# A change to a kernel

A Trainium2 kernel in Tile. Each change is traced through the code before it is run; then its result is given, and at the end why.

## The inputs

The reference program's inputs, by name, type and shape:

~~~text
x: float32 [128, 128, 256]
adj: int32 [128, 128, 128]
L0_gnn_W: float32 [256, 256]
L0_gnn_a_src: float32 [4, 64]
L0_gnn_a_dst: float32 [4, 64]
L1_gnn_weight: float32 [3, 256, 256]
L1_gnn_w_ih: float32 [768, 256]
L1_gnn_w_hh: float32 [768, 256]
L1_gnn_b_ih: float32 [768]
L1_gnn_b_hh: float32 [768]
L2_gnn_adj: float32 [1]
L2_gnn_weight: float32 [4, 256, 256]
L2_gnn_bias: float32 [256]
L3_gnn_W: float32 [256, 256]
L3_gnn_a: float32 [1, 512]
~~~

## The kernel

This version passes the check below.

~~~python
from contextlib import ExitStack
import concourse.bass as bass
import concourse.tile as tile
from concourse import mybir
from concourse.bass import ts
from concourse.masks import make_identity
from concourse._compat import with_exitstack
F32 = mybir.dt.float32
BF16 = mybir.dt.bfloat16
I32 = mybir.dt.int32
AF = mybir.ActivationFunctionType
ALU = mybir.AluOpType
AX = mybir.AxisListType
P = 128
N = 128
D = 256
C = D // P
H, F = 4, 64
L = 3
R = 4
Q = 32
G = 4
GATES, OTHERS = 4, 4
EPS = 1e-5
SLOPE = 0.2
NEG = -1e30
SEL = {"r": 0, "z": 1, "nh": 2, "ni": 2}
TERMS = {"r": {"h0", "h1", "a0", "a1"}, "z": {"h0", "h1", "a0", "a1"}, "nh": {"h0", "h1"}, "ni": {"a0", "a1"}}
AHEAD, BEHIND = 1, 1
STEPS = """
tttttttttttttttttttttttttttttttttttttttttttttttttttttttttttttttttttttttttttttttttttttttttttttttttttt
ttttttttttttttttttttlllhhhhhhhhhhhhhhhhhhhhhhhhhhhhhhhhhhhhhhhhhhhhhhhhhhhhhhhhhhhhhhhhhhhhhhhhhhhhh
hhhhhhhhhhhhhhhhhhhhhhhhhhhhhhhhhhhhhhhhhhhbbbbbbbbbbbbbbbbbbbbbbbbbbbbbbbbbbbbbbbbbbbbbbbbbbbbbbbbb
bbbbbbbbbbbbbbbbbbbbbbbbbbbbbbbbbbbbbbbbbbbbbbbbbbbbbbbbbbbbbbbbbbbbbbbbbbbbbbbbbbbbbbbbbbbbbbbbbbbb
bbbbbbbbbbbbbbbbbbbbbbbbbbbbbbbbbbbbbbbbbbbm
"""
LETTERS = {"b": ("b", 0), "h": ("h", 1), "l": ("l", 1), "m": ("l", 0), "t": ("t", -1)}
ORDER = [LETTERS[s] for s in STEPS if s in LETTERS]
@with_exitstack
def kernel_body(ctx: ExitStack, tc: tile.TileContext, a: dict, out: bass.AP):
    nc = tc.nc
    x, adj = a["x"], a["adj"]
    B = x.shape[0]
    NG = B // G
    cp = ctx.enter_context(tc.tile_pool(name="const", bufs=1))
    sp = ctx.enter_context(tc.tile_pool(name="work", bufs=1))
    dp = ctx.enter_context(tc.tile_pool(name="scratch", bufs=2, space=bass.MemoryType.DRAM))
    pp = ctx.enter_context(tc.tile_pool(name="psum", bufs=1, space=bass.MemoryType.PSUM))
    def bank(*shape, tag="ps"):
        t = pp.tile([P, 512], F32, tag=tag, name=tag, bufs=GATES if tag == "gate" else OTHERS)
        n = 1
        for s in shape:
            n *= s
        if len(shape) == 1:
            return t[:, :n]
        names = "abcd"[: len(shape)]
        sizes = {k: s for k, s in zip(names[1:], shape[1:])}
        return t[:, :n].rearrange(f"p ({' '.join(names)}) -> p {' '.join(names)}", **sizes)
    def matmul(ps, lhsT, rhs, start=True, stop=True):
        nc.tensor.matmul(ps, lhsT, rhs, start=start, stop=stop)
    def transpose(ps, src):
        nc.tensor.transpose(ps, src, ident)
    ident = cp.tile([P, P], F32, tag="ident", name="ident")
    make_identity(nc, ident)
    neghalf = cp.tile([P, G], F32, tag="neghalf", name="neghalf")
    nc.gpsimd.memset(neghalf, -0.5)
    negone = cp.tile([P, 1], F32, tag="negone", name="negone")
    nc.gpsimd.memset(negone, -1.0)
    unmet = cp.tile([P, NG], F32, tag="unmet", name="unmet")
    def squares(t, src):
        for b in range(P // Q):
            nc.sync.dma_start(
                t[ts(b, Q)].rearrange("r (i s) -> r i s", s=Q),
                src.rearrange("(i r) m -> r i m", r=Q)[:, :, ts(b, Q)],
            )
    def load_adj(st):
        st["adj"] = sp.tile([P, G, N], I32, tag="adj", name=f"adj_{st['g']}", bufs=5)
        nc.sync.dma_start(st["adj"], adj[st["graphs"]].rearrange("g n m -> n g m"))
    def load_rows(st):
        st["x0"] = sp.tile([P, G, D], F32, tag="x0", name=f"x0_{st['g']}")
        nc.sync.dma_start(st["x0"], x[st["graphs"]].rearrange("g n d -> n g d"))
    def load_x_squares(st):
        st["x0s"] = sp.tile([P, C, G * N], F32, tag="x0s", name=f"x0s_{st['g']}")
        for c in range(C):
            squares(st["x0s"][:, c, :], x[st["graphs"]].rearrange("g n d -> (g n) d")[:, ts(c, P)])
    def load_adj_squares(st):
        st["adj_s"] = sp.tile([P, G * N], I32, tag="adj_s", name=f"adj_s_{st['g']}")
        squares(st["adj_s"], adj[st["graphs"]].rearrange("g n m -> (g n) m"))
    def loads(st):
        for load in (load_x_squares, load_adj, load_rows, load_adj_squares):
            if st["g"] != 0 or load is load_adj_squares:
                load(st)
            yield
    def state(g):
        return {"g": g, "graphs": slice(g * G, (g + 1) * G), "relations": 1, "first": g == 0, "last": g == NG - 1}
    states = {0: state(0)}
    w0 = cp.tile([P, C, D + 2 * H], F32, tag="w0", name="w0")
    nc.sync.dma_start(w0[:, :, :D], a["L0_gnn_W"].rearrange("(c p) o -> p c o", p=P))
    vec = sp.tile([P, 4, D], F32, tag="y", name="vec", bufs=2)
    nc.sync.dma_start(vec[:, 0, :], a["L0_gnn_a_src"].rearrange("h f -> (h f)").partition_broadcast(P))
    nc.sync.dma_start(vec[:, 1, :], a["L0_gnn_a_dst"].rearrange("h f -> (h f)").partition_broadcast(P))
    load_x_squares(states[0])
    load_adj(states[0])
    w1 = []
    for l, tag in enumerate(("hr", "xb", "x3T")):
        w1.append(sp.tile([P, C, D], F32, tag=tag, name=f"w1_{l}"))
        nc.sync.dma_start(w1[l], a["L1_gnn_weight"][l].rearrange("(c p) o -> p c o", p=P))
    wih = []
    for e, tag in enumerate(("wh3", "x2")):
        wih.append(sp.tile([P, 3 * D], F32, tag=tag, name=f"wih_{e}"))
        nc.sync.dma_start(wih[e], a["L1_gnn_w_ih"][e * P : (e + 1) * P, :])
    load_rows(states[0])
    whh = cp.tile([P, C, 3 * D], F32, tag="whh", name="whh")
    nc.sync.dma_start(whh, a["L1_gnn_w_hh"].rearrange("(c p) o -> p c o", p=P))
    bih = cp.tile([P, 3 * C], F32, tag="bih", name="bih")
    nc.sync.dma_start(bih, a["L1_gnn_b_ih"])
    bhh = cp.tile([P, 3 * C], F32, tag="bhh", name="bhh")
    nc.sync.dma_start(bhh, a["L1_gnn_b_hh"])
    w3 = cp.tile([P, C, D + 2], F32, tag="w3", name="w3")
    nc.sync.dma_start(w3[:, :, :D], a["L3_gnn_W"].rearrange("(c p) o -> p c o", p=P))
    nc.sync.dma_start(vec[:, 2, :], a["L3_gnn_a"][0, :D].partition_broadcast(P))
    nc.sync.dma_start(vec[:, 3, :], a["L3_gnn_a"][0, D:].partition_broadcast(P))
    w2 = cp.tile([P, C, D], F32, tag="w2", name="w2")
    def load_w2(t, r):
        nc.sync.dma_start(t, a["L2_gnn_weight"][r].rearrange("(c p) o -> p c o", p=P))
        return t
    load_w2(w2, 0)
    b2 = cp.tile([P, D], F32, tag="b2", name="b2")
    nc.sync.dma_start(b2, a["L2_gnn_bias"].partition_broadcast(P))
    for i in range(4):
        for c in range(C):
            w, nh = (w0, H) if i < 2 else (w3, 1)
            prod = sp.tile([P, D], F32, tag="n", name=f"prod_{c}_{i}", bufs=2)
            nc.vector.tensor_mul(prod, w[:, c, :D], vec[:, i, :])
            lo = D + i % 2 * nh
            nc.vector.tensor_reduce(w[:, c, lo : lo + nh], prod.rearrange("p (h f) -> p h f", h=nh), AX.X, ALU.add)
    identb = cp.tile([P, P], BF16, tag="identb", name="identb")
    nc.vector.tensor_copy(identb, ident)
    picks = {}
    for S in (G * H, G):
        one = sp.tile([3 * S, S], F32, tag="pick", name=f"one_{S}", bufs=2)
        nc.vector.tensor_add(one, ident[: 3 * S, :S], ident[: 3 * S, S : 2 * S])
        nc.vector.tensor_add(one, one, ident[: 3 * S, 2 * S : 3 * S])
        picks[S] = cp.tile([3 * S, S, P], BF16, tag=f"pick{S}", name=f"pick_{S}")
        nc.vector.tensor_copy(picks[S], one.unsqueeze(2).to_broadcast([3 * S, S, P]))
    bhalf = cp.tile([P, 2 * C], F32, tag="bhalf", name="bhalf")
    nc.vector.tensor_add(bhalf, bih[:, : 2 * C], bhh[:, : 2 * C])
    nc.vector.tensor_scalar(bhalf, bhalf, 0.5, None, ALU.mult)
    bhn = cp.tile([P, C], F32, tag="bhn", name="bhn")
    nc.vector.tensor_scalar(bhn, bhh[:, 2 * C :], 0.5, None, ALU.mult)
    wc = cp.tile([P, L, C, 3 * D], F32, tag="wc", name="wc")
    def fold_weights():
        for l in range(L):
            w1T = sp.tile([P, C, D], F32, tag="agT", name=f"w1T_{l}", bufs=4)
            for e in range(C):
                ps = bank(C, P)
                for c in range(C):
                    transpose(ps[:, c, :], w1[l][:, c, ts(e, P)])
                nc.scalar.copy(w1T[:, e, :].rearrange("p (c d) -> p c d", c=C), ps)
            for c in range(C):
                for lo, hi in ((0, 512), (512, 3 * D)):
                    ps = bank(hi - lo)
                    for e in range(C):
                        matmul(ps, w1T[:, e, ts(c, P)], wih[e][:, lo:hi], start=e == 0, stop=e == C - 1)
                    nc.vector.tensor_copy(wc[:, l, c, lo:hi], ps)
    def to_dram(name, *parts):
        d = dp.tile([sum(part.shape[1] for part in parts) * P, P], F32, tag="turn", name=f"d_{name}", bufs=4)
        lo = 0
        for part in parts:
            hi = lo + part.shape[1] * P
            nc.sync.dma_start(d[lo:hi].rearrange("(k p) m -> p k m", p=P), part)
            lo = hi
        return d
    def from_dram(name, d):
        t = sp.tile([P, d.shape[0]], F32, tag="sq", name=f"sq_{name}", bufs=4)
        squares(t, d)
        return t
    def turn_rows(st, x, tag, name, bufs, by_pe):
        if by_pe:
            yield
            yield
            t = sp.tile([P, C, G * N], F32, tag=tag, name=name, bufs=bufs)
            for c in range(C):
                ps = bank(G, N)
                for g in range(G):
                    transpose(ps[:, g, :], x[:, g, ts(c, P)])
                nc.scalar.copy(t[:, c, :].rearrange("p (g n) -> p g n", g=G), ps)
        else:
            d = to_dram(name, *(x[:, :, ts(c, P)] for c in range(C)))
            yield
            s = from_dram(name, d)
            yield
            t = sp.tile([P, C, G * N], F32, tag=tag, name=name, bufs=bufs)
            nc.vector.transpose(t.rearrange("p c m -> p (c m)"), s)
        st[tag] = t
        yield
    def layernorm(y, st, name, bufs=1):
        g0 = st["g"]
        sums = sp.tile([P, G, 6], F32, tag="st", name=f"st_{name}_{g0}", bufs=2)
        mv = sp.tile([P, G, 2], F32, tag="mv", name=f"mv_{name}_{g0}", bufs=2)
        rs = sp.tile([P, G], F32, tag="rs", name=f"rs_{name}_{g0}", bufs=2)
        mr = sp.tile([P, G], F32, tag="mr", name=f"mr_{name}_{g0}", bufs=2)
        def half(k):
            for g in range(k, k + 2):
                nc.vector.bn_stats(sums[:, g, :], y[:, g, :])
        def rest():
            for g in range(G):
                nc.vector.bn_aggr(mv[:, g, :], sums[:, g, :])
            nc.vector.tensor_scalar(rs, mv[:, :, 1], EPS, None, ALU.add)
            nc.gpsimd.tensor_tensor(rs, rs, neghalf[:, :G], ALU.pow)
            yield
            nc.vector.scalar_tensor_tensor(mr, mv[:, :, 0], -1.0, rs, ALU.mult, ALU.mult)
            yield
            o = sp.tile([P, G, D], F32, tag=name, name=f"{name}_{g0}", bufs=bufs)
            for g in range(G):
                nc.scalar.activation(
                    o[:, g, :], y[:, g, :], AF.Identity, bias=mr[:, g : g + 1], scale=rs[:, g : g + 1]
                )
                if g % 2:
                    yield
            st[name] = o
        return half, rest
    def residual_elu_norm(y, xin, st, name, layer, bufs=1):
        g0 = st["g"]
        half, rest = layernorm(y, st, name, bufs)
        halves = [slice(k, k + 2) for k in range(0, G, 2)]
        ts_ = []
        for s in halves:
            t = sp.tile([P, 2, D], F32, tag="elu", name=f"elu_{layer}_{g0}_{s.start}", bufs=2)
            ts_.append(t)
            nc.vector.tensor_scalar(t, y[:, s], 0.0, None, ALU.min)
            yield
            nc.scalar.activation(t, t, AF.Exp)
            yield
        for s, t in zip(halves, ts_):
            nc.vector.scalar_tensor_tensor(t, y[:, s], 0.0, t, ALU.max, ALU.add)
            nc.vector.scalar_tensor_tensor(y[:, s], t, -1.0, xin[:, s], ALU.add, ALU.add)
            yield
            half(s.start)
            yield
        yield from rest()
    def softmax_unscaled(em, nm, den, cols):
        nc.vector.scalar_tensor_tensor(em, em, SLOPE, em, ALU.mult, ALU.max)
        nc.vector.tensor_reduce(nm[:, cols], em, AX.X, ALU.max, negate=True)
        yield
        for r, i in enumerate(range(cols.start, cols.stop)):
            nc.scalar.activation(
                em[:, r, :], em[:, r, :], AF.Exp, bias=nm[:, i : i + 1], accum_out=den[:, i : i + 1]
            )
            if r % 4 == 3:
                yield
    def as_rows(st, cols, name):
        h = cols.shape[2]
        t = sp.tile([P, 3, G, h], BF16, tag="split", name=f"split_{name}", bufs=2)
        r = sp.tile([P, G, h], F32, tag="rest", name=f"rest_{name}", bufs=2)
        nc.vector.tensor_copy(t[:, 0], cols)
        nc.vector.tensor_sub(r, cols, t[:, 0])
        nc.vector.tensor_copy(t[:, 1], r)
        nc.vector.tensor_sub(t[:, 2], r, t[:, 1])
        yield
        k = 3 * G * h
        ps = pp.tile([P, 1024], BF16, tag="ps", name="psb", bufs=OTHERS)[:k, :N]
        nc.tensor.transpose(ps, t.rearrange("p k g h -> p (k g h)"), identb)
        yield
        st["rows"] = sp.tile([k, N], BF16, tag="rows", name=f"rows_{name}", bufs=2)
        nc.scalar.copy(st["rows"], ps)
        yield
    def absent(adj_t, name):
        nbias = sp.tile([P, G, N], F32, tag="nbias", name=f"nbias_{name}", bufs=2)
        nc.vector.tensor_scalar(nbias, adj_t, 0.0, NEG, ALU.is_le, ALU.mult)
        return nbias
    def head(st):
        g0, adj_t = st["g"], st["adj"]
        by_pe = st["first"]
        xT = sp.tile([P, C, G * N], F32, tag="x0T", name=f"x0T_{g0}")
        nc.vector.transpose(xT.rearrange("p c m -> p (c m)"), st["x0s"].rearrange("p c m -> p (c m)"))
        yield
        nbias = absent(adj_t, f"0_{g0}")
        yield
        if st["relations"] < R:
            above = sp.tile([P, G, N], F32, tag="adj_T", name=f"above_{g0}")
            nc.scalar.activation(above, adj_t, AF.Relu, bias=negone, accum_out=unmet[:, g0 : g0 + 1])
        yield
        wh = sp.tile([P, G, D + 2 * H], F32, tag="wh0", name=f"wh0_{g0}")
        for g in range(G):
            ps = bank(D + 2 * H)
            for c in range(C):
                matmul(ps, xT[:, c, ts(g, N)], w0[:, c, :], start=c == 0, stop=c == C - 1)
            yield
            nc.scalar.copy(wh[:, g, :], ps)
            yield
        yield from as_rows(st, wh[:, :, D + H :], f"0_{g0}")
        rows = st["rows"]
        nm = sp.tile([P, G * H], F32, tag="nm", name=f"nm0_{g0}", bufs=2)
        den = sp.tile([P, G * H], F32, tag="den", name=f"den0_{g0}", bufs=2)
        ems = []
        for k in range(0, G, 2):
            em = sp.tile([P, 2, H, N], F32, tag="em", name=f"em0_{g0}_{k}", bufs=2)
            for g in range(k, k + 2):
                ps = bank(H, N)
                for h in range(H):
                    matmul(ps[:, h, :], picks[G * H][:, g * H + h, :], rows)
                yield
                for h in range(H):
                    nc.vector.scalar_tensor_tensor(
                        em[:, g - k, h, :], ps[:, h, :], wh[:, g, D + h : D + h + 1], nbias[:, g, :], ALU.add, ALU.add
                    )
                yield
            blocks = em.rearrange("p g h n -> p (g h) n")
            yield from softmax_unscaled(blocks, nm, den, slice(k * H, (k + 2) * H))
            ems.append(em if by_pe else to_dram(f"em0_{g0}_{k}", blocks))
            yield
        for i, k in enumerate(range(0, G, 2)):
            if not by_pe:
                ems[i] = from_dram(f"em0_{g0}_{k}", ems[i])
            yield
        y = sp.tile([P, G, D], F32, tag="y", name=f"y0_{g0}", bufs=2)
        nc.vector.reciprocal(den, den)
        yield
        for i, k in enumerate(range(0, G, 2)):
            aT = sp.tile([P, 2, H, N], F32, tag="aT", name=f"aT0_{g0}_{k}", bufs=2)
            if by_pe:
                for j in range(2):
                    ps = bank(H, N)
                    for h in range(H):
                        transpose(ps[:, h, :], ems[i][:, j, h, :])
                    nc.vector.tensor_copy(aT[:, j], ps)
            else:
                nc.vector.transpose(aT.rearrange("p g h n -> p (g h n)"), ems[i])
            yield
            cols = slice(k * H, (k + 2) * H)
            ps = bank(2, H, F)
            for j in range(2):
                for h in range(H):
                    matmul(ps[:, j, h, :], aT[:, j, h, :], wh[:, k + j, ts(h, F)])
            yield
            nc.vector.tensor_tensor(
                y[:, k : k + 2, :].rearrange("p g (h f) -> p (g h) f", h=H),
                ps.rearrange("p g h f -> p (g h) f"),
                den[:, cols].unsqueeze(2).to_broadcast([P, 2 * H, F]),
                ALU.mult,
            )
            yield
        yield from residual_elu_norm(y, st["x0"], st, "x1", "0", bufs=2)
        st["edge"] = sp.tile([P, G, N], F32, tag="edge", name=f"edge_{g0}", bufs=2)
        nc.vector.tensor_scalar(st["edge"], adj_t, 0.0, None, ALU.not_equal)
        yield
        yield from turn_rows(st, st["x1"], "hT", f"h0T_{g0}", 3, by_pe)
    def neighbours(src, edge, name, into, c):
        ps = bank(G, N)
        for g in range(G):
            matmul(ps[:, g, :], src[:, g, :], edge[:, g, :])
        yield
        into[c] = sp.tile([P, G * N], F32, tag="agT", name=name, bufs=4)
        nc.vector.tensor_copy(into[c], ps.rearrange("p g n -> p (g n)"))
        yield
    def body(st):
        g0, x1, edge, hT = st["g"], st["x1"], st["edge"], st["hT"]
        agT = {}
        for c in range(C):
            yield from neighbours(x1[:, :, ts(c, P)], edge, f"agT0{c}_{g0}", agT, c)
        turns = None
        for l in range(L):
            hn = sp.tile([P, C, G * N], F32, tag="hT", name=f"h{l + 1}T_{g0}", bufs=3)
            ag_next = {}
            def turn(c, hn=hn, into=ag_next, l=l):
                if l == L - 1:
                    return
                ps = bank(G, N)
                for g in range(G):
                    transpose(ps[:, g, :], hn[:, c, ts(g, N)])
                yield
                hN = sp.tile([P, G, N], F32, tag="hN", name=f"h{l + 1}N{c}_{g0}", bufs=2)
                nc.scalar.copy(hN, ps)
                yield
                yield from neighbours(hN, edge, f"agT{l + 1}{c}_{g0}", into, c)
            late = []
            for c in range(C):
                gate = {}
                n = sp.tile([P, G * N], F32, tag="n", name=f"n{l}{c}_{g0}", bufs=2)
                d = sp.tile([P, G * N], F32, tag="d", name=f"d{l}{c}_{g0}", bufs=2)
                def part(name, *terms, c=c, gate=gate, l=l, hT=hT, agT=agT):
                    fresh = name not in gate
                    if fresh:
                        gate[name] = bank(G * N, tag="gate"), {"h0", "h1", "a0", "a1"} & TERMS[name]
                    ps, left = gate[name]
                    for term in terms:
                        k = int(term[1])
                        w, v = (whh, hT[:, k, :]) if term[0] == "h" else (wc[:, l], agT[k])
                        left.remove(term)
                        matmul(ps, w[:, k, ts(SEL[name] * C + c, P)], v, start=fresh, stop=not left)
                        fresh = False
                def sigmoid(name, col, c=c, gate=gate, l=l):
                    t = sp.tile([P, G * N], F32, tag="rz", name=f"{name}{l}{c}_{g0}", bufs=3)
                    nc.scalar.activation(t, gate[name][0], AF.Tanh, bias=bhalf[:, col : col + 1], scale=0.5)
                    return t
                def new(c=c, gate=gate, n=n, sigmoid=sigmoid):
                    tr = sigmoid("r", c)
                    yield
                    nc.scalar.activation(n, gate["nh"][0], AF.Identity, bias=bhn[:, c : c + 1], scale=0.5)
                    yield
                    nc.vector.scalar_tensor_tensor(n, tr, 1.0, n, ALU.add, ALU.mult)
                    yield
                def new_rest(c=c, gate=gate, n=n, d=d, hT=hT):
                    nc.vector.tensor_add(n, n, gate["ni"][0])
                    yield
                    nc.scalar.activation(n, n, AF.Tanh, bias=bih[:, 2 * C + c : 2 * C + c + 1])
                    yield
                    nc.gpsimd.tensor_sub(d, hT[:, c, :], n)
                    yield
                def update(c=c, d=d, n=n, hn=hn, sigmoid=sigmoid):
                    tz = sigmoid("z", C + c)
                    yield
                    nc.vector.scalar_tensor_tensor(d, tz, 1.0, d, ALU.add, ALU.mult)
                    nc.vector.scalar_tensor_tensor(hn[:, c, :], d, 0.5, n, ALU.mult, ALU.add)
                    yield
                if c == 0 and l > 0:
                    part("r", "h0", "a0")
                    yield
                    part("nh", "h0")
                    part("ni", "a0")
                    yield
                    yield from late_update
                    part("z", "h0", "a0")
                    yield
                    turned = late_turn
                    next(turned)
                    yield
                    part("r", "h1")
                    part("nh", "h1")
                    yield
                    next(turned)
                    yield
                    part("z", "h1")
                    yield
                    next(turned)
                    yield
                    next(turned)
                    yield
                    part("r", "a1")
                    yield
                    yield from new()
                    part("ni", "a1")
                    yield
                    yield from new_rest()
                    part("z", "a1")
                    yield
                else:
                    part("r", "h0", "h1")
                    yield
                    if c > 0:
                        yield from late_update
                    part("r", "a0", "a1")
                    yield
                    turned = late_turn if c > 0 else iter(())
                    for _ in turned:
                        yield
                        break
                    part("nh", "h0", "h1")
                    yield
                    yield from new()
                    for _ in turned:
                        yield
                        break
                    part("ni", "a0", "a1")
                    yield
                    yield from new_rest()
                    yield from turned
                    part("z", "h0", "h1")
                    yield
                    part("z", "a0", "a1")
                    yield
                late_update, late_turn = update(), turn(c)
            hT, agT = hn, ag_next
        yield from late_update
        st["h"] = hT
    def tail(st):
        g0, x1, hT, adj_t, relations = st["g"], st["x1"], st["h"], st["adj"], st["relations"]
        y = sp.tile([P, G, D], F32, tag="y", name=f"y1_{g0}", bufs=2)
        for c in range(C):
            ps = bank(G, N)
            for g in range(G):
                transpose(ps[:, g, :], hT[:, c, ts(g, N)])
            yield
            nc.vector.tensor_add(y[:, :, ts(c, P)], ps, x1[:, :, ts(c, P)])
            yield
        half, rest = layernorm(y, st, "x2")
        for k in range(0, G, 2):
            half(k)
            yield
        yield from rest()
        x2 = st["x2"]
        xb = sp.tile([P, G, D], F32, tag="xb", name=f"xb_{g0}")
        for g in range(G):
            nc.gpsimd.tensor_add(xb[:, g, :], x2[:, g, :], b2)
        yield
        adj_T = sp.tile([P, G, N], I32, tag="adj_T", name=f"adj_T_{g0}")
        nc.vector.transpose(adj_T.rearrange("p g n -> p (g n)"), st["adj_s"])
        y = sp.tile([P, G, D], F32, tag="y", name=f"y2_{g0}", bufs=2)
        half, rest = layernorm(y, st, "x3", bufs=2)
        step = G // relations
        for k in range(0, G, step):
            rel = sp.tile([P, step, relations, N], F32, tag="rel", name=f"rel_{g0}_{k}")
            for r in range(relations):
                nc.vector.tensor_scalar(rel[:, :, r, :], adj_T[:, k : k + step, :], float(r + 1), None, ALU.is_equal)
            yield
            hr = sp.tile([P, C, step, relations, N], F32, tag="hr", name=f"hr_{g0}_{k}")
            for c in range(C):
                ps = bank(step, relations, N)
                for g in range(k, k + step):
                    matmul(ps[:, g - k], x2[:, g, ts(c, P)], rel[:, g - k])
                yield
                nc.scalar.copy(hr[:, c], ps)
                yield
            for pair in range(k, k + step, 2):
                graphs = range(pair, min(pair + 2, k + step))
                ps = bank(len(graphs), D)
                for i in graphs:
                    for r in range(relations):
                        w = w2 if r == 0 else load_w2(sp.tile([P, C, D], F32, tag="w2r", name=f"w2r_{r}_{i}"), r)
                        for c in range(C):
                            matmul(
                                ps[:, i - pair, :],
                                hr[:, c, i - k, r, :],
                                w[:, c, :],
                                start=r == 0 and c == 0,
                                stop=r == relations - 1 and c == C - 1,
                            )
                yield
                s = slice(graphs.start, graphs.stop)
                nc.vector.tensor_add(y[:, s, :], ps, xb[:, s, :])
                yield
        for k in range(0, G, 2):
            half(k)
            yield
        yield from rest()
        x3 = st["x3"]
        nbias = absent(adj_t, f"3_{g0}")
        yield
        yield from turn_rows(st, x3, "x3T", f"x3T_{g0}", 1, st["last"])
        xT = st["x3T"]
        wh = sp.tile([P, G, D + 2], F32, tag="wh3", name=f"wh3_{g0}")
        for g in range(G):
            ps = bank(D + 2)
            for c in range(C):
                matmul(ps, xT[:, c, ts(g, N)], w3[:, c, :], start=c == 0, stop=c == C - 1)
            yield
            nc.scalar.copy(wh[:, g, :], ps)
            yield
        yield from as_rows(st, wh[:, :, D + 1 :], f"3_{g0}")
        em = sp.tile([P, G, N], F32, tag="em3", name=f"em3_{g0}")
        nm = sp.tile([P, G], F32, tag="nm", name=f"nm3_{g0}", bufs=2)
        den = sp.tile([P, G], F32, tag="den", name=f"den3_{g0}", bufs=2)
        ps = bank(G, N)
        for g in range(G):
            matmul(ps[:, g, :], picks[G][:, g, :], st["rows"])
        yield
        for g in range(G):
            nc.vector.scalar_tensor_tensor(
                em[:, g, :], ps[:, g, :], wh[:, g, D : D + 1], nbias[:, g, :], ALU.add, ALU.add
            )
        yield
        yield from softmax_unscaled(em, nm, den, slice(0, G))
        nc.vector.reciprocal(den, den)
        yield
        aT = sp.tile([P, G, N], F32, tag="aT3", name=f"aT3_{g0}")
        ps = bank(G, N)
        for g in range(G):
            transpose(ps[:, g, :], em[:, g, :])
        yield
        nc.scalar.copy(aT, ps)
        yield
        y = sp.tile([P, G, D], F32, tag="y", name=f"y3_{g0}", bufs=2)
        for k in range(0, G, 2):
            ps = bank(2, D)
            for g in range(k, k + 2):
                matmul(ps[:, g - k, :], aT[:, g, :], wh[:, g, :D])
            yield
            nc.vector.tensor_tensor(
                y[:, k : k + 2, :], ps, den[:, k : k + 2].unsqueeze(2).to_broadcast([P, 2, D]), ALU.mult
            )
            yield
        yield from residual_elu_norm(y, x3, st, "o", "3")
        nc.sync.dma_start(out[st["graphs"]].rearrange("g n d -> n g d"), st["o"])
        yield
    running = {}
    def advance(which, g):
        if not 0 <= g < NG:
            return
        st = states.setdefault(g, state(g))
        if (which, g) not in running:
            running[which, g] = {"l": loads, "h": head, "b": body, "t": tail}[which](st)
        next(running[which, g], None)
    for p in range(-AHEAD, NG + BEHIND):
        if p == 0:
            fold_weights()
        for which, ahead in ORDER:
            advance(which, p + ahead)
    last = {}
    for i in nc.cur_bb.bb.instructions:
        if i.engine in last and i.opcode != "TilePoolBoundary":
            tc.add_manual_dep(
                i,
                last[i.engine].name,
                mybir.DependencyInfo(mybir.DependencyClass.NoSync, mybir.DependencyReason.DATA),
                reason="in the order written",
            )
        if i.opcode != "TilePoolBoundary":
            last[i.engine] = i
    total = sp.tile([P, 1], F32, tag="total", name="total")
    nc.vector.tensor_reduce(total, unmet, AX.X, ALU.add)
    ones = sp.tile([P, 1], F32, tag="ones", name="ones")
    nc.vector.memset(ones, 1.0)
    ps = bank(1)
    matmul(ps[:1, :], total, ones)
    again = sp.tile([1, 1], I32, tag="again", name="again")
    nc.vector.tensor_scalar(again, ps[:1, :], 0.0, None, ALU.is_gt)
    redo = nc.values_load(again[:1, :1], min_val=0, max_val=1)
    with tc.If(redo > 0):
        with tc.For_i(0, B, G) as first:
            graphs = bass.ds(first, G)
            st = {"g": "all", "graphs": graphs, "relations": R, "first": False, "last": False}
            for stage in (loads, head, body, tail):
                for _ in stage(st):
                    pass
_INS = [
    "x", "adj", "L0_gnn_W", "L0_gnn_a_src", "L0_gnn_a_dst", "L1_gnn_weight", "L1_gnn_w_ih", "L1_gnn_w_hh",
    "L1_gnn_b_ih", "L1_gnn_b_hh", "L2_gnn_weight", "L2_gnn_bias", "L3_gnn_W", "L3_gnn_a",
]
_OUT = ((128, 128, 256), "float32")
def kernel(**inputs):
    import numpy as _np
    import concourse.bacc as _bacc
    import concourse.tile as _tile
    from concourse import mybir as _mybir
    from concourse.bass_utils import run_bass_kernel_spmd as _run
    laid = {name: _np.asarray(inputs[name]) for name in _INS}
    for name in ("L1_gnn_w_ih", "L1_gnn_w_hh", "L3_gnn_W"):
        laid[name] = laid[name].T
    for name in ("L1_gnn_b_ih", "L1_gnn_b_hh"):
        laid[name] = laid[name].reshape(-1, P).T
    nc = _bacc.Bacc("TRN2", target_bir_lowering=False, num_devices=1)
    arrays, args = {}, {}
    for name in _INS:
        v = _np.ascontiguousarray(laid[name])
        arrays[f"in_{name}_dram"] = v
        args[name] = nc.dram_tensor(
            f"in_{name}_dram", v.shape, _mybir.dt.from_np(v.dtype), kind="ExternalInput"
        ).ap()
    shape, dtype = _OUT
    out = nc.dram_tensor("out_0_dram", shape, _mybir.dt.from_np(_np.dtype(dtype)), kind="ExternalOutput").ap()
    with _tile.TileContext(nc) as tc:
        kernel_body(tc, args, out)
    r = _run(nc, [arrays], core_ids=[0])
    return r.results[0]["out_0_dram"]
~~~

## The check

Each version is built for the chip and then run in the instruction-level simulator with its race detector on. The run must end, and the outputs must be finite and agree with the reference within bounds. A version can fail by a data race, a semaphore race, a deadlock, NaN or inf, wrong values, a read of memory that it has not written, or a refusal by the build. The simulator fills memory that was never written with NaN and refuses most reads of bytes that still belong to an earlier tile. Tile gives a tile its slot at its first write; tiles of one tag take their slots in the order in which the code first writes them, while other ready work may be reordered; a deadlock over slots is found when the kernel is built.

## Change 1, to the kernel above

~~~diff
--- before.py
+++ after.py
@@ -46,8 +46,12 @@
     sp = ctx.enter_context(tc.tile_pool(name="work", bufs=1))
     dp = ctx.enter_context(tc.tile_pool(name="scratch", bufs=2, space=bass.MemoryType.DRAM))
     pp = ctx.enter_context(tc.tile_pool(name="psum", bufs=1, space=bass.MemoryType.PSUM))
+    taken = {}
+    def ring(pool, shape, dtype, tag, name, bufs):
+        k = taken[tag] = (taken.get(tag, -1) + 1) % bufs
+        return pool.tile(shape, dtype, tag=f"{tag}_{k}", name=name, bufs=1)
     def bank(*shape, tag="ps"):
-        t = pp.tile([P, 512], F32, tag=tag, name=tag, bufs=GATES if tag == "gate" else OTHERS)
+        t = ring(pp, [P, 512], F32, tag, tag, GATES if tag == "gate" else OTHERS)
         n = 1
         for s in shape:
             n *= s
@@ -74,7 +78,7 @@
                 src.rearrange("(i r) m -> r i m", r=Q)[:, :, ts(b, Q)],
             )
     def load_adj(st):
-        st["adj"] = sp.tile([P, G, N], I32, tag="adj", name=f"adj_{st['g']}", bufs=5)
+        st["adj"] = ring(sp, [P, G, N], I32, "adj", f"adj_{st['g']}", 5)
         nc.sync.dma_start(st["adj"], adj[st["graphs"]].rearrange("g n m -> n g m"))
     def load_rows(st):
         st["x0"] = sp.tile([P, G, D], F32, tag="x0", name=f"x0_{st['g']}")
@@ -96,17 +100,17 @@
     states = {0: state(0)}
     w0 = cp.tile([P, C, D + 2 * H], F32, tag="w0", name="w0")
     nc.sync.dma_start(w0[:, :, :D], a["L0_gnn_W"].rearrange("(c p) o -> p c o", p=P))
-    vec = sp.tile([P, 4, D], F32, tag="y", name="vec", bufs=2)
+    vec = ring(sp, [P, 4, D], F32, "y", "vec", 2)
     nc.sync.dma_start(vec[:, 0, :], a["L0_gnn_a_src"].rearrange("h f -> (h f)").partition_broadcast(P))
     nc.sync.dma_start(vec[:, 1, :], a["L0_gnn_a_dst"].rearrange("h f -> (h f)").partition_broadcast(P))
     load_x_squares(states[0])
     load_adj(states[0])
     w1 = []
-    for l, tag in enumerate(("hr", "xb", "x3T")):
+    for l, tag in enumerate(("hr", "xb", "x3T_0")):
         w1.append(sp.tile([P, C, D], F32, tag=tag, name=f"w1_{l}"))
         nc.sync.dma_start(w1[l], a["L1_gnn_weight"][l].rearrange("(c p) o -> p c o", p=P))
     wih = []
-    for e, tag in enumerate(("wh3", "x2")):
+    for e, tag in enumerate(("wh3", "x2_0")):
         wih.append(sp.tile([P, 3 * D], F32, tag=tag, name=f"wih_{e}"))
         nc.sync.dma_start(wih[e], a["L1_gnn_w_ih"][e * P : (e + 1) * P, :])
     load_rows(states[0])
@@ -130,7 +134,7 @@
     for i in range(4):
         for c in range(C):
             w, nh = (w0, H) if i < 2 else (w3, 1)
-            prod = sp.tile([P, D], F32, tag="n", name=f"prod_{c}_{i}", bufs=2)
+            prod = ring(sp, [P, D], F32, "n", f"prod_{c}_{i}", 2)
             nc.vector.tensor_mul(prod, w[:, c, :D], vec[:, i, :])
             lo = D + i % 2 * nh
             nc.vector.tensor_reduce(w[:, c, lo : lo + nh], prod.rearrange("p (h f) -> p h f", h=nh), AX.X, ALU.add)
@@ -138,7 +142,7 @@
     nc.vector.tensor_copy(identb, ident)
     picks = {}
     for S in (G * H, G):
-        one = sp.tile([3 * S, S], F32, tag="pick", name=f"one_{S}", bufs=2)
+        one = ring(sp, [3 * S, S], F32, "pick", f"one_{S}", 2)
         nc.vector.tensor_add(one, ident[: 3 * S, :S], ident[: 3 * S, S : 2 * S])
         nc.vector.tensor_add(one, one, ident[: 3 * S, 2 * S : 3 * S])
         picks[S] = cp.tile([3 * S, S, P], BF16, tag=f"pick{S}", name=f"pick_{S}")
@@ -151,7 +155,7 @@
     wc = cp.tile([P, L, C, 3 * D], F32, tag="wc", name="wc")
     def fold_weights():
         for l in range(L):
-            w1T = sp.tile([P, C, D], F32, tag="agT", name=f"w1T_{l}", bufs=4)
+            w1T = ring(sp, [P, C, D], F32, "agT", f"w1T_{l}", 4)
             for e in range(C):
                 ps = bank(C, P)
                 for c in range(C):
@@ -164,7 +168,7 @@
                         matmul(ps, w1T[:, e, ts(c, P)], wih[e][:, lo:hi], start=e == 0, stop=e == C - 1)
                     nc.vector.tensor_copy(wc[:, l, c, lo:hi], ps)
     def to_dram(name, *parts):
-        d = dp.tile([sum(part.shape[1] for part in parts) * P, P], F32, tag="turn", name=f"d_{name}", bufs=4)
+        d = ring(dp, [sum(part.shape[1] for part in parts) * P, P], F32, "turn", f"d_{name}", 4)
         lo = 0
         for part in parts:
             hi = lo + part.shape[1] * P
@@ -172,14 +176,14 @@
             lo = hi
         return d
     def from_dram(name, d):
-        t = sp.tile([P, d.shape[0]], F32, tag="sq", name=f"sq_{name}", bufs=4)
+        t = ring(sp, [P, d.shape[0]], F32, "sq", f"sq_{name}", 4)
         squares(t, d)
         return t
     def turn_rows(st, x, tag, name, bufs, by_pe):
         if by_pe:
             yield
             yield
-            t = sp.tile([P, C, G * N], F32, tag=tag, name=name, bufs=bufs)
+            t = ring(sp, [P, C, G * N], F32, tag, name, bufs)
             for c in range(C):
                 ps = bank(G, N)
                 for g in range(G):
@@ -190,16 +194,16 @@
             yield
             s = from_dram(name, d)
             yield
-            t = sp.tile([P, C, G * N], F32, tag=tag, name=name, bufs=bufs)
+            t = ring(sp, [P, C, G * N], F32, tag, name, bufs)
             nc.vector.transpose(t.rearrange("p c m -> p (c m)"), s)
         st[tag] = t
         yield
     def layernorm(y, st, name, bufs=1):
         g0 = st["g"]
-        sums = sp.tile([P, G, 6], F32, tag="st", name=f"st_{name}_{g0}", bufs=2)
-        mv = sp.tile([P, G, 2], F32, tag="mv", name=f"mv_{name}_{g0}", bufs=2)
-        rs = sp.tile([P, G], F32, tag="rs", name=f"rs_{name}_{g0}", bufs=2)
-        mr = sp.tile([P, G], F32, tag="mr", name=f"mr_{name}_{g0}", bufs=2)
+        sums = ring(sp, [P, G, 6], F32, "st", f"st_{name}_{g0}", 4)
+        mv = ring(sp, [P, G, 2], F32, "mv", f"mv_{name}_{g0}", 4)
+        rs = ring(sp, [P, G], F32, "rs", f"rs_{name}_{g0}", 4)
+        mr = ring(sp, [P, G], F32, "mr", f"mr_{name}_{g0}", 4)
         def half(k):
             for g in range(k, k + 2):
                 nc.vector.bn_stats(sums[:, g, :], y[:, g, :])
@@ -211,7 +215,7 @@
             yield
             nc.vector.scalar_tensor_tensor(mr, mv[:, :, 0], -1.0, rs, ALU.mult, ALU.mult)
             yield
-            o = sp.tile([P, G, D], F32, tag=name, name=f"{name}_{g0}", bufs=bufs)
+            o = ring(sp, [P, G, D], F32, name, f"{name}_{g0}", bufs)
             for g in range(G):
                 nc.scalar.activation(
                     o[:, g, :], y[:, g, :], AF.Identity, bias=mr[:, g : g + 1], scale=rs[:, g : g + 1]
@@ -226,7 +230,7 @@
         halves = [slice(k, k + 2) for k in range(0, G, 2)]
         ts_ = []
         for s in halves:
-            t = sp.tile([P, 2, D], F32, tag="elu", name=f"elu_{layer}_{g0}_{s.start}", bufs=2)
+            t = ring(sp, [P, 2, D], F32, "elu", f"elu_{layer}_{g0}_{s.start}", 2)
             ts_.append(t)
             nc.vector.tensor_scalar(t, y[:, s], 0.0, None, ALU.min)
             yield
@@ -251,22 +255,22 @@
                 yield
     def as_rows(st, cols, name):
         h = cols.shape[2]
-        t = sp.tile([P, 3, G, h], BF16, tag="split", name=f"split_{name}", bufs=2)
-        r = sp.tile([P, G, h], F32, tag="rest", name=f"rest_{name}", bufs=2)
+        t = ring(sp, [P, 3, G, h], BF16, "split", f"split_{name}", 2)
+        r = ring(sp, [P, G, h], F32, "rest", f"rest_{name}", 2)
         nc.vector.tensor_copy(t[:, 0], cols)
         nc.vector.tensor_sub(r, cols, t[:, 0])
         nc.vector.tensor_copy(t[:, 1], r)
         nc.vector.tensor_sub(t[:, 2], r, t[:, 1])
         yield
         k = 3 * G * h
-        ps = pp.tile([P, 1024], BF16, tag="ps", name="psb", bufs=OTHERS)[:k, :N]
+        ps = ring(pp, [P, 1024], BF16, "ps", "psb", OTHERS)[:k, :N]
         nc.tensor.transpose(ps, t.rearrange("p k g h -> p (k g h)"), identb)
         yield
-        st["rows"] = sp.tile([k, N], BF16, tag="rows", name=f"rows_{name}", bufs=2)
+        st["rows"] = ring(sp, [k, N], BF16, "rows", f"rows_{name}", 2)
         nc.scalar.copy(st["rows"], ps)
         yield
     def absent(adj_t, name):
-        nbias = sp.tile([P, G, N], F32, tag="nbias", name=f"nbias_{name}", bufs=2)
+        nbias = ring(sp, [P, G, N], F32, "nbias", f"nbias_{name}", 2)
         nc.vector.tensor_scalar(nbias, adj_t, 0.0, NEG, ALU.is_le, ALU.mult)
         return nbias
     def head(st):
@@ -291,11 +295,11 @@
             yield
         yield from as_rows(st, wh[:, :, D + H :], f"0_{g0}")
         rows = st["rows"]
-        nm = sp.tile([P, G * H], F32, tag="nm", name=f"nm0_{g0}", bufs=2)
-        den = sp.tile([P, G * H], F32, tag="den", name=f"den0_{g0}", bufs=2)
+        nm = ring(sp, [P, G * H], F32, "nm0", f"nm0_{g0}", 2)
+        den = ring(sp, [P, G * H], F32, "den0", f"den0_{g0}", 2)
         ems = []
         for k in range(0, G, 2):
-            em = sp.tile([P, 2, H, N], F32, tag="em", name=f"em0_{g0}_{k}", bufs=2)
+            em = ring(sp, [P, 2, H, N], F32, "em", f"em0_{g0}_{k}", 2)
             for g in range(k, k + 2):
                 ps = bank(H, N)
                 for h in range(H):
@@ -314,11 +318,11 @@
             if not by_pe:
                 ems[i] = from_dram(f"em0_{g0}_{k}", ems[i])
             yield
-        y = sp.tile([P, G, D], F32, tag="y", name=f"y0_{g0}", bufs=2)
+        y = ring(sp, [P, G, D], F32, "y", f"y0_{g0}", 2)
         nc.vector.reciprocal(den, den)
         yield
         for i, k in enumerate(range(0, G, 2)):
-            aT = sp.tile([P, 2, H, N], F32, tag="aT", name=f"aT0_{g0}_{k}", bufs=2)
+            aT = ring(sp, [P, 2, H, N], F32, "aT", f"aT0_{g0}_{k}", 2)
             if by_pe:
                 for j in range(2):
                     ps = bank(H, N)
@@ -342,26 +346,26 @@
             )
             yield
         yield from residual_elu_norm(y, st["x0"], st, "x1", "0", bufs=2)
-        st["edge"] = sp.tile([P, G, N], F32, tag="edge", name=f"edge_{g0}", bufs=2)
+        st["edge"] = ring(sp, [P, G, N], F32, "edge", f"edge_{g0}", 2)
         nc.vector.tensor_scalar(st["edge"], adj_t, 0.0, None, ALU.not_equal)
         yield
-        yield from turn_rows(st, st["x1"], "hT", f"h0T_{g0}", 3, by_pe)
+        yield from turn_rows(st, st["x1"], "h0T", f"h0T_{g0}", 1, by_pe)
     def neighbours(src, edge, name, into, c):
         ps = bank(G, N)
         for g in range(G):
             matmul(ps[:, g, :], src[:, g, :], edge[:, g, :])
         yield
-        into[c] = sp.tile([P, G * N], F32, tag="agT", name=name, bufs=4)
+        into[c] = ring(sp, [P, G * N], F32, "agT", name, 4)
         nc.vector.tensor_copy(into[c], ps.rearrange("p g n -> p (g n)"))
         yield
     def body(st):
-        g0, x1, edge, hT = st["g"], st["x1"], st["edge"], st["hT"]
+        g0, x1, edge, hT = st["g"], st["x1"], st["edge"], st["h0T"]
         agT = {}
         for c in range(C):
             yield from neighbours(x1[:, :, ts(c, P)], edge, f"agT0{c}_{g0}", agT, c)
         turns = None
         for l in range(L):
-            hn = sp.tile([P, C, G * N], F32, tag="hT", name=f"h{l + 1}T_{g0}", bufs=3)
+            hn = ring(sp, [P, C, G * N], F32, "hT", f"h{l + 1}T_{g0}", 2)
             ag_next = {}
             def turn(c, hn=hn, into=ag_next, l=l):
                 if l == L - 1:
@@ -370,15 +374,15 @@
                 for g in range(G):
                     transpose(ps[:, g, :], hn[:, c, ts(g, N)])
                 yield
-                hN = sp.tile([P, G, N], F32, tag="hN", name=f"h{l + 1}N{c}_{g0}", bufs=2)
+                hN = ring(sp, [P, G, N], F32, "hN", f"h{l + 1}N{c}_{g0}", 2)
                 nc.scalar.copy(hN, ps)
                 yield
                 yield from neighbours(hN, edge, f"agT{l + 1}{c}_{g0}", into, c)
             late = []
             for c in range(C):
                 gate = {}
-                n = sp.tile([P, G * N], F32, tag="n", name=f"n{l}{c}_{g0}", bufs=2)
-                d = sp.tile([P, G * N], F32, tag="d", name=f"d{l}{c}_{g0}", bufs=2)
+                n = ring(sp, [P, G * N], F32, "n", f"n{l}{c}_{g0}", 2)
+                d = ring(sp, [P, G * N], F32, "d", f"d{l}{c}_{g0}", 2)
                 def part(name, *terms, c=c, gate=gate, l=l, hT=hT, agT=agT):
                     fresh = name not in gate
                     if fresh:
@@ -391,7 +395,7 @@
                         matmul(ps, w[:, k, ts(SEL[name] * C + c, P)], v, start=fresh, stop=not left)
                         fresh = False
                 def sigmoid(name, col, c=c, gate=gate, l=l):
-                    t = sp.tile([P, G * N], F32, tag="rz", name=f"{name}{l}{c}_{g0}", bufs=3)
+                    t = ring(sp, [P, G * N], F32, "rz", f"{name}{l}{c}_{g0}", 3)
                     nc.scalar.activation(t, gate[name][0], AF.Tanh, bias=bhalf[:, col : col + 1], scale=0.5)
                     return t
                 def new(c=c, gate=gate, n=n, sigmoid=sigmoid):
@@ -472,11 +476,11 @@
                     yield
                 late_update, late_turn = update(), turn(c)
             hT, agT = hn, ag_next
+        st["h"] = hT
         yield from late_update
-        st["h"] = hT
     def tail(st):
         g0, x1, hT, adj_t, relations = st["g"], st["x1"], st["h"], st["adj"], st["relations"]
-        y = sp.tile([P, G, D], F32, tag="y", name=f"y1_{g0}", bufs=2)
+        y = ring(sp, [P, G, D], F32, "y", f"y1_{g0}", 2)
         for c in range(C):
             ps = bank(G, N)
             for g in range(G):
@@ -496,7 +500,7 @@
         yield
         adj_T = sp.tile([P, G, N], I32, tag="adj_T", name=f"adj_T_{g0}")
         nc.vector.transpose(adj_T.rearrange("p g n -> p (g n)"), st["adj_s"])
-        y = sp.tile([P, G, D], F32, tag="y", name=f"y2_{g0}", bufs=2)
+        y = ring(sp, [P, G, D], F32, "y", f"y2_{g0}", 2)
         half, rest = layernorm(y, st, "x3", bufs=2)
         step = G // relations
         for k in range(0, G, step):
@@ -549,8 +553,8 @@
             yield
         yield from as_rows(st, wh[:, :, D + 1 :], f"3_{g0}")
         em = sp.tile([P, G, N], F32, tag="em3", name=f"em3_{g0}")
-        nm = sp.tile([P, G], F32, tag="nm", name=f"nm3_{g0}", bufs=2)
-        den = sp.tile([P, G], F32, tag="den", name=f"den3_{g0}", bufs=2)
+        nm = ring(sp, [P, G], F32, "nm3", f"nm3_{g0}", 2)
+        den = ring(sp, [P, G], F32, "den3", f"den3_{g0}", 2)
         ps = bank(G, N)
         for g in range(G):
             matmul(ps[:, g, :], picks[G][:, g, :], st["rows"])
@@ -570,7 +574,7 @@
         yield
         nc.scalar.copy(aT, ps)
         yield
-        y = sp.tile([P, G, D], F32, tag="y", name=f"y3_{g0}", bufs=2)
+        y = ring(sp, [P, G, D], F32, "y", f"y3_{g0}", 2)
         for k in range(0, G, 2):
             ps = bank(2, D)
             for g in range(k, k + 2):
~~~

### Trace

1. The diff, hunk by hunk.
- `ring` is new. A counter per tag picks `k`, and each tile is requested from the one-slot tag `{tag}_{k}`.
- `bank` and `psb` use rings `ps` (4) and `gate` (4) in PSUM.
- `adj` becomes a ring of 5. `vec` joins ring `y` (2).
- `w1` uses `x3T_0` and `wih` uses `x2_0`.
- `prod`, `one`, `w1T`, `turn` (DRAM, 4) and `sq` (4) become rings.
- `turn_rows` targets become rings.
- The layernorm statistics become rings of 4, up from 2. Its output, `elu`, `split`, `rest`, `rows` and `nbias` become rings.
- `nm`/`den` split into `nm0`/`nm3` and `den0`/`den3`. `em`, `aT`, `y` and `edge` become rings.
- The head's turned rows move from tag `hT` (3 slots, shared) to `h0T` with `bufs` 1. The body's `hn` uses ring `hT` of 2. The body reads `st["h0T"]`.
- `agT`, `hN`, `n`, `d` and `rz` become rings.
- `st["h"] = hT` moves before the last `late_update`.

2. Ring arithmetic. The first call gives `taken.get(tag, -1) + 1 = 0`, so the slots run 0, 1, ..., bufs-1, 0. Is every tag called with one `bufs` value? `ps` uses OTHERS both times and `agT` uses 4 both times. `n`, `y` and `nbias` use 2, and `x3` uses 2. This closes.

3. Borrowed tags. `x3T` has `bufs` 1, so its only name is `x3T_0`. `x2` keeps layernorm's default `bufs=1`, hence `x2_0`. The borrowed `w1` and `wih` are last read in `fold_weights` at p=0, and the first tail is at p=1. No borrowed name is left without its partner.

4. Stage order, needed for every lifetime. `STEPS` reads all t, then lll, then all h, then all b, then m. So one p writes tail(p-1), three loads of p+1, head(p+1), body(p), and the fourth load of p. The stages are not interleaved inside a p. At p=-1 only the loads and head of group 0 exist. p=0 writes `fold_weights`, then head(1), then body(0).

5. Does head(p+1) really finish inside the h steps?
- Its yields are 3 at the start, 8 for `wh`, 3 for `as_rows`, 16 for the two score blocks, and 2 for the `from_dram` loop.
- Then come 1 for the reciprocal, 6 for aggregation, 12 for ELU plus norm, 1 for `edge`, and 3 for `turn_rows`. The total is 55.
- The string holds about 77 h letters on its second line and more on the third. The head therefore ends, `h0T` write included, before the first b of the same p.

6. Ring `y`. `vec` takes 0 and y0_0 takes 1; y0_1 takes 0 at p=0. At p=1 the tail takes 1, 0, 1 and head(2) takes 0. Is y0_1 finished before y2_0 takes slot 0? Its readers end in head(1), written at p=0. Is y1_0 finished before y3_0? Its statistics and normalisation precede the x3 stage. A middle p repeats four uses over two slots with the same distances. Closed.

7. Ring `agT`. The three `w1T` take 0, 1, 2. Body(0) then takes 3, 0 for layer 0, 1, 2 for layer 1, and 3, 0 for layer 2. The tile for layer 2, c=0 is written during layer 1's second half, after layer 0's `a0` matmuls. Its c=1 tile reuses slot 0 after layer 0's `a1` matmuls. Closed.

8. Ring `hT` with 2. h1T takes 0, h2T takes 1, h3T takes 0. h3T's first write is the layer 2 update, after layer 1's matmuls and `nc.gpsimd.tensor_sub(d, hT[:, c, :], n)` have read h1T. Tail(0) reads slot 0 at p=1, before body(1), whose h1T takes slot 1. The final update of h3T still runs after the moved `st["h"]`: that line only stores a handle, and the b steps are ample. Closed.

9. Tag `h0T` with one slot. Who holds h0T_0 when h0T_1 is first written?
- Head(0), at p=-1, fills h0T_0 with `transpose` and `nc.scalar.copy`.
- Its readers are in body(0): `(whh, hT[:, k, :])` in `part`, and the `tensor_sub` of `new_rest` in layer 0.
- By steps 4 and 5, head(1) is written at p=0 before body(0). Its last act is `t = ring(...)` followed by `nc.vector.transpose(t.rearrange(...), s)` into `h0T_0`, the same one-slot tag.

Two live tiles are required: h0T_0 and h0T_1. The former tag had three slots, which held h0T_0, h0T_1 and h1T. Then h2T took the slot of h0T_0.

10. Could the scheduler run body(0)'s readers before that transpose? The loop over `nc.cur_bb.bb.instructions` adds `tc.add_manual_dep` from each instruction to the previous one on its engine. Vector order is therefore fixed as h0T_1's transpose, then body(0)'s `nc.vector.tensor_copy(into[c], ...)`.

Could the readers avoid Vector? PE may issue body(0)'s first neighbour matmuls and possibly the `h0`, `h1` part of gate `r`. Next in PE order is `part("r", "a0", "a1")`, which reads `agT[0]`, produced by the Vector copy that sits behind the transpose. `part("nh", "h0", "h1")`, a reader of h0T_0, comes after it on PE. The Pool subtraction reading h0T_0 also needs `n`, which passes through Vector.

The cycle is: h0T_1 transpose (Vector) waits for the release of h0T_0; the release waits for `nh` on PE; `nh` follows `r` with `a0`; that waits for the agT copy on Vector; that copy follows the transpose. No edge depends on timing.

11. Does the `by_pe` path change this? `by_pe` is `st["first"]`, true only for group 0, so head(1) uses the Vector path. The cycle is already closed at p=0. A middle p=15 would have the same shape with h0T_16 against h0T_15. At p=31, the last with a body, head(32) does not exist.

12. Remaining places. `x1` and `edge` keep 2: head(p+1) takes the slot left by group p-1, whose tail was written first. `adj` holds 5, enough for groups p-1 to p+1. `rz`, with 3, has at most a pending `z` and the next `r`. `em` and `aT` hold both halves of one head. The 4 `ps` banks plus 4 `gate` banks make the 8 PSUM banks, as before. SBUF growth is well under 1 KiB (small statistics; `h0T` 1 plus `hT` 2 equals the former 3). No operand changes engine or memory.

13. Weighing. The rings of steps 6 to 8 and 12 keep enough distance. The `h0T` tag has one slot for two tiles whose lifetimes overlap in the written order, and the order edges forbid escape. The wait is circular on every schedule, starting with group 1, and a slot cycle is found at the build before any value is computed. Forecast: a deadlock over the single `h0T` slot.

Verdict before the run: it deadlocks (chance of passing: 3 in 100).

### Result

The version deadlocked.

~~~text
DeadlockException: Deadlock detected!
Tile h0T_1_607 (needed by I-608, InstStreamTranspose from kernel.py::198) is waiting for a slot of tag 'h0T_0' of pool 'work' (bufs=1); all of that tag's slots are held by h0T_0_333.
If the tiles on a line above must be live at the same time, raise bufs= for their tag or give some of them another tag.
  line 656, in kernel: with _tile.TileContext(nc) as tc:
~~~

## Trying a fix

Steps 9 and 10 found this: `h0T_1_607`, needed by I-608 at line 198, waits for `h0T_0`, held by `h0T_0_333`. Two turned tiles need two slots; to keep three overall, h2T takes the slot not last given to `h0T`, while h1T and h3T share one.

~~~diff
--- before.py
+++ after.py
@@ -350,5 +350,5 @@
         nc.vector.tensor_scalar(st["edge"], adj_t, 0.0, None, ALU.not_equal)
         yield
-        yield from turn_rows(st, st["x1"], "h0T", f"h0T_{g0}", 1, by_pe)
+        yield from turn_rows(st, st["x1"], "h0T", f"h0T_{g0}", 2, by_pe)
     def neighbours(src, edge, name, into, c):
         ps = bank(G, N)
@@ -366,5 +366,6 @@
         turns = None
         for l in range(L):
-            hn = ring(sp, [P, C, G * N], F32, "hT", f"h{l + 1}T_{g0}", 2)
+            tag = f"h0T_{(taken['h0T'] + 1) % 2}" if l == 1 else "hT_0"
+            hn = sp.tile([P, C, G * N], F32, tag=tag, name=f"h{l + 1}T_{g0}", bufs=1)
             ag_next = {}
             def turn(c, hn=hn, into=ag_next, l=l):
~~~

h0T_0 and h0T_1 now differ in slot. h2T follows h0T of its own group, or in the last group the idle slot; h3T follows h1T; every earlier reader is written first. A fourth 4 KiB tile is avoided: recounted use is about 207.5 of 208 KiB, so one more would overflow. The remaining risks are that narrow margin and a hidden second cycle; both weigh less than the closed order. Chance of passing: 86 in 100.

The patched version passed the check.

The run confirms that separate slots for `h0T_0` and `h0T_1` end the deadlock; the patched version was not run on a chip. The patch cures the fault and keeps three slots, but gives up the `hT` ring of two. h2T also takes the idle slot in the redo pass, not only in the last group. The 207.5 KiB estimate and the fourth tile's overflow were not tested. By the code, `STEPS` is another place to mend: with body(p) written before head(p+1), the two turned tiles would not overlap.

## Why change 1 failed

The rule comes from the code: a one-slot tag cannot hold two tiles whose lifetimes overlap in the written order when, in an order fixed by `tc.add_manual_dep`, a reader of the first can run only after the second's first write or work queued behind it. Before the change, tag `hT` with `bufs` 3 protected these lines. Its pool gave each tile whichever slot was free at its first write, so the next group's turned rows never had to wait for those still being read.

On a chip. The build stops while the instructions are being ordered, so no program exists and nothing reaches a chip.

The trace in hindsight. The forecast was right, and by the real cause. Steps 9 and 10 decided it and hold, and step 5 supplied the count: 3+8+3+16+2+1+6+12+1+3 = 55.

The failing run itself settles nothing about the rings of steps 6 to 8 and 12. The patched version keeps the rings of steps 6, 7 and 12 and passes, so with the patched slots they hold in the simulator. It replaces the `hT` ring of step 8, so its pass does not test that ring.

To carry over. When a change leaves a tile fewer slots in a kernel whose engine order is fixed as written, find where the next tile of its tag is first written, here by counting the generator steps. Then check that every reader of the tile whose slot it takes stands before that write, or can run without anything queued behind it.
